# A change to a kernel

A Trainium2 kernel in raw Bass. Each change is traced through the code before it is run; then its result is given, and at the end why.

## The kernel

This version passes the check below. Parts that the changes do not touch are left out, as marked.

~~~python
from contextlib import ExitStack
import concourse.bass as bass
from concourse import mybir
ALU = mybir.AluOpType
ACT = mybir.ActivationFunctionType
F32 = mybir.dt.float32
F32R = mybir.dt.float32r
I32 = mybir.dt.int32
P = 128
BANK = 512
STEPS = 5
EPS = 1e-5
NEG_BIG = 9000000000000000.0
SLOTS = 11264
Z, R, H = 0, 1, 2
def gat_ggnn_kernel(nc, x, adj, a, in_W, in_b, out_W, out_b, r_W, r_b, z_W, z_b, h_W, h_b,
                    o1_W, o1_b, o2_W, o2_b, out):
    N, DIM = x.shape
    assert DIM == 2 * P and N % 2 == 0
    NT = -(-N // P)
    LAST = N - (NT - 1) * P
    rows = [P] * (NT - 1) + [LAST]
    FT = NT - 1
    G3 = 3 * DIM
    TPC = BANK // P
    starts = list(range(0, N, BANK))
    chunks = [(c0, min(BANK, N - c0)) for c0 in starts]
    NC = len(chunks)
    LC = NC - 1
# ... lines 30 to 33 left out
    x1_dram = nc.dram_tensor("x1_scratch", (N, DIM), F32).ap()
    ctx = ExitStack()
    with ctx:
        base = -(-nc.sbuf_base // 32) * 32
        def place(name, shape, dtype, offset):
            words = 1
            for n in shape[1:]:
                words *= n
            offset += offset % 8
            assert base + offset + 4 * words <= nc.sbuf_usable_end, (name, offset)
            return nc.alloc_sbuf_tensor_at(name, shape, dtype, offset=base + offset, align_bytes=8), \
                offset + 4 * words
        A_rows, at = place("A_rows", [P, NT, N], F32R, 0)
        cols_at = at
        A_cols, at = place("A_cols", [P, NT, N], F32R, at)
        ident, at = place("ident", [P, P], F32, at)
        beta, at = place("beta", [P, 2, 6], F32, at)
        gate_b, at = place("gate_b", [P, 6], F32, at)
        arena = at
        W_hi, at = place("W_hi", [P, 6, G3], F32R, arena)
        W_lo, at = place("W_lo", [P, 6, G3], F32R, at)
        nodes_at = at
        S_hi, lo_at = place("S_hi", [P, NT, DIM], F32R, nodes_at)
        S_lo, at = place("S_lo", [P, NT, DIM], F32R, lo_at)
        ST, at = place("ST", [P, 2, N], F32, at)
        uv_at = at
        UV_hi, at = place("UV_hi", [P, 4, BANK], F32R, at)
        UV_lo, at = place("UV_lo", [P, 4, BANK], F32R, at)
        SC_hi, at = place("SC_hi", [P, 2, BANK], F32R, at)
        SC_lo, at = place("SC_lo", [P, 2, BANK], F32R, at)
        tmp, at = place("tmp", [P, BANK], F32, at)
        degree_at = at
        DEG, at = place("DEG", [P, 2, N], F32, at)
        A_int, at = place("A_int", [P, 2, N], I32, arena)
        scores, at = place("scores", [P, 2, N], F32, at)
        leaky, at = place("leaky", [P, 1, N], F32, at)
        b_row, at = place("b_row", [P, N], F32, at)
        A_sum, at = place("A_sum", [P, N], F32, nodes_at + 2 * NT * DIM * 4)
        PT, at = place("PT", [P, 2, NT, P], F32, nodes_at)
        h, at = place("h", [P, NT, DIM], F32, lo_at)
        product, at = place("product", [P, NT, DIM], F32, nodes_at)
        W_f32, at = place("W_f32", [P, 6, G3], F32, uv_at)
        X, at = place("X", [P, NT, DIM], F32, at)
        assert at <= degree_at + 4 * N
        at = nodes_at + 2 * NT * DIM * 4 + 4 * N
        stats, at = place("stats", [P, NT, 6], F32, at)
        mean_var, at = place("mean_var", [P, NT, 2], F32, at)
        std, at = place("std", [P, NT], F32, at)
        rstd, at = place("rstd", [P, NT], F32, at)
        newton, at = place("newton", [P, NT], F32, at)
        a_col, at = place("a_col", [P, NT], F32, at)
        b_col, at = place("b_col", [P, NT], F32, at)
        row_max, at = place("row_max", [P, NT], F32, at)
        neg_max, at = place("neg_max", [P, NT], F32, at)
        row_sum, at = place("row_sum", [P, NT], F32, at)
        inv_sum, at = place("inv_sum", [P, NT], F32, at)
        ones, at = place("ones", [P, P], F32R, at)
        assert at <= uv_at
        gate_nat, at = place("gate_nat", [P, 3, 2, G3], F32, cols_at)
        gate_T, at = place("gate_T", [P, 4, G3], F32, at)
        msg_nat, at = place("msg_nat", [P, 2, 2, DIM], F32, at)
        msg_bias, at = place("msg_bias", [P, 2, 2], F32, at)
        a_bc, at = place("a_bc", [P, 2, DIM], F32, at)
        assert at <= 2 * cols_at
        o_nat, at = place("o_nat", [P, 2, 2, DIM], F32, 0)
        o_T, at = place("o_T", [P, 2, 2, DIM], F32, at)
        o1_bias, at = place("o1_bias", [P, 2], F32, at)
        o2_bias, at = place("o2_bias", [P, DIM], F32, at)
        x1_back, at = place("x1_back", [P, NT, DIM], F32, at)
        result, at = place("result", [P, NT, DIM], F32, at)
        assert at <= cols_at
        YT, at = place("YT", [P, 2, N], F32, cols_at)
        def f32(ap):
            return ap.bitcast(F32)
        uvp = ctx.enter_context(nc.psum_tensor("uvp", [P, 4, BANK], F32))
        gp = ctx.enter_context(nc.psum_tensor("gp", [P, 4, BANK], F32))
        def sem(name):
            return ctx.enter_context(nc.semaphore(name))
        a_in, msg_in, bias_in = sem("a_in"), sem("msg_in"), sem("bias_in")
        x_in = [sem(f"x_in{q}") for q in range(NC)]
        gate_in = [sem(f"gate_in{g}") for g in range(3)]
        adj_in = [sem("adj_in_even"), sem("adj_in_odd")]
        x1_out, o_in, x1_in, result_out = sem("x1_out"), sem("o_in"), sem("x1_in"), sem("result_out")
        ident_ready = sem("ident_ready")
        var_ready, std_ready = sem("var_ready"), sem("std_ready")
        b_ready, b_full, b_copied, a_ready = sem("b_ready"), sem("b_full"), sem("b_copied"), sem("a_ready")
        wt_full, wt_copied = sem("wt_full"), sem("wt_copied")
        fused_full, fused_copied = sem("fused_full"), sem("fused_copied")
        beta_full, beta_ready = sem("beta_full"), sem("beta_ready")
        converted, summed = sem("converted"), sem("summed")
        at_full, at_copied = sem("at_full"), sem("at_copied")
        leaky_ready, score_ready, prob_ready = sem("leaky_ready"), sem("score_ready"), sem("prob_ready")
        pt_full, pt_copied = sem("pt_full"), sem("pt_copied")
        att_full, x1_ready = sem("att_full"), sem("x1_ready")
        w_hi_ready, w_ready = sem("w_hi_ready"), sem("w_ready")
        ln2_ready, ln2_T_full, st_ready = (sem(n) for n in
                                                        ("ln2_ready", "ln2_T_full", "st_ready"))
        degree_full, degree_ready = sem("degree_full"), sem("degree_ready")
# ... lines 132 to 138 left out
        t_full, t_hi, t_ready = sem("t_full"), sem("t_hi"), sem("t_ready")
# ... lines 140 to 142 left out
        pool_done = sem("pool_done")
        ln2_banks = [uvp[:, 0, :], uvp[:, 1, :], uvp[:, 2, :], uvp[:, 3, :], gp[:, 3, :], uvp[:, 0, :]]
        fills = [list(range(q, min(q + TPC, NT))) for q in range(0, NT, TPC)]
        NF = len(fills)
        block = ctx.enter_context(nc.Block())
        @block.sync
        def _(sp):
            for q in range(NC):
                t0, t1 = chunk_tiles[q][0], min(chunk_tiles[q][-1] + 1, FT)
                sp.dma_start(X[:, t0:t1, :],
                             x[t0 * P:t1 * P, :].rearrange("(t p) d -> p t d", p=P)).then_inc(x_in[q], 16)
            sp.dma_start(X[0:LAST, FT, :], x[FT * P:N, :]).then_inc(x_in[LC], 16)
            sp.dma_start(a_bc[:, :, :].rearrange("p k d -> p (k d)"),
                         a.rearrange("k o -> o k").to_broadcast([P, 2 * DIM])).then_inc(a_in, 16)
            for g, w in ((Z, z_W), (R, r_W), (H, h_W)):
                sp.dma_start(gate_nat[:, g, :, :], w.rearrange("(c p) k -> p c k", p=P)).then_inc(gate_in[g], 16)
            for k, w in enumerate((in_W, out_W)):
                sp.dma_start(msg_nat[:, k, :, :], w.rearrange("(c p) k -> p c k", p=P)).then_inc(msg_in, 16)
            with nc.allow_non_contiguous_dma(reason="256 biases, one to a partition"):
                for k, b in enumerate((in_b, out_b)):
                    sp.dma_start(msg_bias[:, k, :], b.rearrange("(c p) -> p c", p=P)).then_inc(bias_in, 16)
                for g, b in ((Z, z_b), (R, r_b), (H, h_b)):
                    sp.dma_start(gate_b[:, 2 * g:2 * g + 2], b.rearrange("(c p) -> p c", p=P)).then_inc(bias_in, 16)
            for t in range(NT):
                if t >= 2:
                    sp.wait_ge(converted, t - 1)
                sp.dma_start(A_int[0:rows[t], t % 2, :],
                             adj[t * P:t * P + rows[t], :]).then_inc(adj_in[t % 2], 16)
            for t in range(NT):
                sp.wait_ge(x1_ready, t + 1)
                sp.dma_start(x1_dram[t * P:t * P + rows[t], :], X[0:rows[t], t, :]).then_inc(x1_out, 16)
            sp.wait_ge(uv_full, 4 * NC * STEPS)
            for k, w in enumerate((o1_W, o2_W)):
                sp.dma_start(o_nat[:, k, :, :], w.rearrange("(c p) k -> p c k", p=P)).then_inc(o_in, 16)
            with nc.allow_non_contiguous_dma(reason="256 biases, one to a partition"):
                sp.dma_start(o1_bias[:, :], o1_b.rearrange("(c p) -> p c", p=P)).then_inc(o_in, 16)
            sp.dma_start(o2_bias[:, :], o2_b.rearrange("(o m) -> o m", o=1).to_broadcast([P, DIM])).then_inc(x1_in, 16)
            sp.dma_start(x1_back[:, 0:FT, :], x1_dram[0:FT * P, :].rearrange("(t p) d -> p t d", p=P)).then_inc(x1_in, 16)
            sp.dma_start(x1_back[0:LAST, FT, :], x1_dram[FT * P:N, :]).then_inc(x1_in, 16)
            n = 0
            for t in range(0, NT, 2):
                n += 1
                sp.wait_ge(result_ready, min(t + 2, NT))
                if t + 1 < FT:
                    sp.dma_start(out[t * P:(t + 2) * P, :].rearrange("(t p) d -> p t d", p=P),
                                 result[:, t:t + 2, :]).then_inc(result_out, 16)
                else:
                    sp.dma_start(out[t * P:t * P + rows[t], :], result[0:rows[t], t, :]).then_inc(result_out, 16)
                    if t + 1 < NT:
                        n += 1
                        sp.dma_start(out[FT * P:N, :], result[0:LAST, FT, :]).then_inc(result_out, 16)
            sp.wait_ge(result_out, 16 * n)
            sp.wait_ge(x1_out, 16 * NT)
        @block.gpsimd
        def _(pool):
            pool.memset(ident[:, :], 0.0).then_inc(pool_done, 1)
            pool.wait_ge(pool_done, 1)
            pool.affine_select(out=ident[:, :], in_=ident[:, :], compare_op=ALU.not_equal, fill=1.0,
                               base=0, pattern=[[-1, P]], channel_multiplier=1).then_inc(ident_ready, 1)
            pool.memset(f32(ones[:, :]), 1.0).then_inc(ident_ready, 1)
            for t in range(NT):
                p = rows[t]
                pool.wait_ge(converted, t + 1)
                src = f32(A_rows[0:p, t, :])
                if t == 0:
                    pool.tensor_copy(A_sum[0:p, :], src).then_inc(summed, 1)
                else:
                    pool.wait_ge(summed, t)
                    pool.tensor_tensor(A_sum[0:p, :], A_sum[0:p, :], src, ALU.add).then_inc(summed, 1)
        @block.scalar
        def _(act):
            act.wait_ge(var_ready, 1)
            act.activation(std[:, :], mean_var[:, :, 1], ACT.Sqrt).then_inc(std_ready, 1)
            for f in range(9):
# ... lines 217 to 219 left out
                kk = 2 * pair if pair < 2 else 4
                act.activation(dst[:, kk:kk + 2, g * DIM:(g + 1) * DIM],
                               gp[:, f % 4, :].rearrange("p (k m) -> p k m", k=2), ACT.Copy).then_inc(wt_copied, 1)
            for q, tiles in enumerate(fills):
                n = min(N, (tiles[-1] + 1) * P) - tiles[0] * P
                act.wait_ge(b_full, q + 1)
                act.activation(b_row[:, tiles[0] * P:tiles[0] * P + n], uvp[:, q, 0:n], ACT.Copy).then_inc(b_copied, 1)
            for kt in range(4):
                act.wait_ge(fused_full, 2 * kt + 1)
                act.activation(W_f32[:, kt, 0:BANK], uvp[:, kt, :], ACT.Copy).then_inc(fused_copied, 1)
                act.wait_ge(fused_full, 2 * kt + 2)
                act.activation(W_f32[:, kt, BANK:G3], gp[:, kt, 0:G3 - BANK], ACT.Copy).then_inc(fused_copied, 1)
            act.wait_ge(beta_full, 1)
            act.activation(beta[:, :, :].rearrange("p k m -> p (k m)"), uvp[:, 3, 0:12], ACT.Copy).then_inc(beta_ready, 1)
            def columns(t):
                p = rows[t]
                for q, tiles in enumerate(fills):
                    act.wait_ge(at_full, NF * t + q + 1)
                    full = [k for k in tiles if k < FT]
                    last = act.activation(A_cols[:, full[0]:full[-1] + 1, t * P:t * P + p],
                                          gp[:, q, 0:len(full) * P].rearrange("p (k i) -> p k i", i=P)[:, :, 0:p],
                                          ACT.Copy)
                    if FT in tiles:
                        last = act.activation(A_cols[0:LAST, FT, t * P:t * P + p],
                                              gp[0:LAST, q, (FT - tiles[0]) * P:(FT - tiles[0]) * P + p],
                                              ACT.Copy)
                    last.then_inc(at_copied, 1)
            def leaky_scores(t):
                if t >= 1:
                    act.wait_ge(score_ready, t)
                act.activation(leaky[0:rows[t], 0, :], b_row[0:rows[t], :], ACT.Identity,
                               bias=a_col[0:rows[t], t:t + 1]).then_inc(leaky_ready, 1)
            act.wait_ge(b_copied, NF)
            act.wait_ge(a_ready, 1)
            leaky_scores(0)
            columns(0)
            columns(1)
            for t in range(NT):
# ... lines 258 to 286 left out
            for c, (c0, n) in enumerate(chunks):
                act.wait_ge(degree_full, c + 1)
                act.activation(DEG[:, 1, c0:c0 + n], gp[:, c, 0:n], ACT.Copy).then_inc(degree_ready, 1)
            act.wait_ge(degree_full, 2 * NC)
            for f in range(2 * NC):
                c, m = divmod(f, 2)
                c0, n = chunks[c]
                bank = ln2_banks[f][:, 0:n]
                act.wait_ge(ln2_T_full, f + 1)
                act.activation(ST[:, m, c0:c0 + n], bank, ACT.Relu).then_inc(st_ready, 1)
            act.wait_ge(w_ready, 3)
            act.wait_ge(x1_out, 16 * NT)
            for c, (c0, n) in enumerate(chunks):
                act.activation(DEG[:, 0, c0:c0 + n], gp[:, c, 0:n], ACT.Copy).then_inc(degree_ready, 1)
            with act.Fori(0, STEPS) as step:
# ... lines 302 to 338 left out
        def _(dve):
            chain = [0]
            def then(instruction):
                chain[0] += 1
                instruction.then_inc(dve_done, 1)
                dve.wait_ge(dve_done, chain[0])
            def statistics(tiles):
                for t in tiles:
                    last = dve.bn_stats(stats[0:rows[t], t, :], X[0:rows[t], t, :])
                then(last)
                for t in tiles:
                    last = dve.bn_aggr(mean_var[0:rows[t], t, :], stats[0:rows[t], t, :])
                return last
            def reciprocal_deviation(turn):
                dve.tensor_scalar(mean_var[:, :, 1], mean_var[:, :, 1], EPS, None, ALU.add).then_inc(var_ready, 1)
                dve.wait_ge(std_ready, turn)
                then(dve.reciprocal(rstd[:, :], std[:, :]))
                then(dve.tensor_tensor(newton[:, :], rstd[:, :], rstd[:, :], ALU.mult))
                then(dve.tensor_tensor(newton[:, :], newton[:, :], mean_var[:, :, 1], ALU.mult))
                then(dve.tensor_scalar(newton[:, :], newton[:, :], -0.5, 1.5, ALU.mult, ALU.add))
                then(dve.tensor_tensor(rstd[:, :], rstd[:, :], newton[:, :], ALU.mult))
            def normalise(t):
                p = rows[t]
                return dve.tensor_scalar(h[0:p, t, :], X[0:p, t, :], mean_var[0:p, t, 0:1], rstd[0:p, t:t + 1],
                                         ALU.subtract, ALU.mult)
            then(dve.memset(mean_var[:, :, :], 1.0))
            for q, tiles in enumerate(chunk_tiles):
                dve.wait_ge(x_in[q], 32 if q == LC else 16)
                last = statistics(tiles)
            then(last)
            reciprocal_deviation(1)
            for t in range(NT):
                last = normalise(t)
            then(last)
            dve.tensor_scalar(h[:, 0:FT, :], h[:, 0:FT, :], 0.0, None, ALU.max)
            then(dve.tensor_scalar(h[0:LAST, FT, :], h[0:LAST, FT, :], 0.0, None, ALU.max))
            def convert(t):
                p = rows[t]
                dve.wait_ge(adj_in[t % 2], 16 * (t // 2 + 1))
                dve.tensor_copy(A_rows[0:p, t, :], A_int[0:p, t % 2, :]).then_inc(converted, 1)
            dve.wait_ge(a_in, 16)
            for half, col, ready in ((1, b_col, b_ready), (0, a_col, a_ready)):
                for t in range(NT):
                    p = rows[t]
                    last = dve.tensor_tensor_reduce(product[0:p, t, :], h[0:p, t, :], a_bc[0:p, half, :], 1.0, 0.0,
                                                    ALU.mult, ALU.add, col[0:p, t:t + 1])
                last.then_inc(ready, 1)
                dve.wait_ge(ready, 1)
            convert(0)
            convert(1)
            def score(t):
                p = rows[t]
                s = scores[0:p, t % 2, :]
                dve.wait_ge(converted, t + 1)
                if t >= 2:
                    dve.wait_ge(pt_full, NF * (t - 1))
                then(dve.tensor_scalar(s, f32(A_rows[0:p, t, :]), 0.0, NEG_BIG, ALU.is_le, ALU.mult))
                dve.wait_ge(leaky_ready, t + 1)
                then(dve.scalar_tensor_tensor(leaky[0:p, 0, :], leaky[0:p, 0, :], 0.01, leaky[0:p, 0, :],
                                              ALU.mult, ALU.max))
                then(dve.tensor_tensor_reduce(s, leaky[0:p, 0, :], s, 1.0, -3.0e38,
                                              ALU.subtract, ALU.max, row_max[0:p, t:t + 1]))
                dve.tensor_scalar(neg_max[0:p, t:t + 1], row_max[0:p, t:t + 1], -1.0, None,
                                  ALU.mult).then_inc(score_ready, 1)
            def residual(t):
                p = rows[t]
                bank = uvp[0:p, 3, 0:DIM] if t % 2 == 0 else gp[0:p, 3, 0:DIM]
                dve.wait_ge(prob_ready, t + 1)
                then(dve.reciprocal(inv_sum[0:p, t:t + 1], row_sum[0:p, t:t + 1]))
                dve.wait_ge(att_full, t + 1)
                last = dve.scalar_tensor_tensor(X[0:p, t, :], bank, inv_sum[0:p, t:t + 1], X[0:p, t, :],
                                                ALU.mult, ALU.add)
                last.then_inc(x1_ready, 1)
                dve.wait_ge(x1_ready, t + 1)
                return statistics([t])
            score(0)
            for t in range(NT):
                if t + 2 < NT:
                    convert(t + 2)
                if t + 1 < NT:
                    score(t + 1)
                if t >= 1:
                    residual(t - 1)
            then(residual(NT - 1))
            reciprocal_deviation(2)
            dve.wait_ge(att_full, NT)
            for t in range(NT):
                last = normalise(t)
            then(last)
            early = len(early_tiles)
            dve.tensor_scalar(S_hi[:, 0:early, :], h[:, 0:early, :], 0.0, None, ALU.max).then_inc(ln2_ready, 1)
            for g in range(3):
                cols = slice(g * DIM, (g + 1) * DIM)
                dve.wait_ge(w_hi_ready, g + 1)
                dve.tensor_tensor(W_lo[:, :, cols], W_f32[:, :, cols], f32(W_hi[:, :, cols]),
                                  ALU.subtract).then_inc(w_ready, 1)
            dve.wait_ge(ln2_T_full, 2 * NC)
            dve.wait_ge(ln2_ready, 1)
            dve.scalar_tensor_tensor(S_lo[:, 0:early, :], h[:, 0:early, :], 0.0, f32(S_hi[:, 0:early, :]),
                                     ALU.max, ALU.subtract).then_inc(t_ready, 1)
            dve.wait_ge(w_ready, 3)
            dve.wait_ge(x1_out, 16 * NT)
            dve.wait_ge(st_ready, 2 * NC)
# ... lines 442 to 521 left out
        def _(pe):
            pe.wait_ge(ident_ready, 2)
            for f in range(9):
# ... lines 525 to 529 left out
                for kk in range(2):
                    for m in range(2):
                        k0 = (2 * pair + kk) * P
                        last = pe.transpose(gp[:, f % 4, kk * DIM + m * P:kk * DIM + (m + 1) * P],
                                            gate_nat[:, g, m, k0:k0 + P], ident[:, :])
                last.then_inc(wt_full, 1)
            pe.wait_ge(b_ready, 1)
            for q, tiles in enumerate(fills):
                for t in tiles:
                    p = rows[t]
                    last = pe.matmul(uvp[:, q, (t - tiles[0]) * P:(t - tiles[0]) * P + p],
                                     b_col[0:p, t:t + 1].to_broadcast([p, P]), ident[0:p, 0:p],
                                     start=True, stop=True)
                last.then_inc(b_full, 1)
            pe.wait_ge(msg_in, 32)
            pe.wait_ge(wt_copied, 9)
            pe.wait_ge(b_copied, NF)
            for kt in range(4):
                k, half = divmod(kt, 2)
                for bank, c0, n in ((uvp, 0, BANK), (gp, BANK, G3 - BANK)):
                    for tt in range(2):
                        last = pe.matmul(bank[:, kt, 0:n], msg_nat[:, k, tt, half * P:(half + 1) * P],
                                         gate_T[:, 2 * k + tt, c0:c0 + n], start=(tt == 0), stop=(tt == 1))
                    last.then_inc(fused_full, 1)
            pe.wait_ge(bias_in, 16 * 5)
            pe.wait_ge(fused_copied, 8)
            for k in range(2):
                for mt in range(6):
                    for tt in range(2):
                        last = pe.matmul(uvp[:, 3, 6 * k + mt:6 * k + mt + 1],
                                         gate_T[:, 2 * k + tt, mt * P:(mt + 1) * P],
                                         msg_bias[:, k, tt:tt + 1], start=(tt == 0), stop=(tt == 1))
            last.then_inc(beta_full, 1)
            pe.wait_ge(beta_ready, 1)
            def transpose_adjacency(t):
                p = rows[t]
                pe.wait_ge(converted, t + 1)
                for q, tiles in enumerate(fills):
                    if t >= 1:
                        pe.wait_ge(at_copied, NF * (t - 1) + q + 1)
                    for k in tiles:
                        last = pe.transpose(gp[0:rows[k], q, (k - tiles[0]) * P:(k - tiles[0]) * P + p],
                                            f32(A_rows[0:p, t, k * P:k * P + rows[k]]), ident[0:p, 0:p])
                    last.then_inc(at_full, 1)
            transpose_adjacency(0)
            transpose_adjacency(1)
            for t in range(NT):
                p = rows[t]
                pe.wait_ge(prob_ready, t + 1)
                for q, tiles in enumerate(fills):
                    if t >= 1:
                        pe.wait_ge(pt_copied, NF * (t - 1) + q + 1)
                    for k in tiles:
                        last = pe.transpose(uvp[0:rows[k], q, (k - tiles[0]) * P:(k - tiles[0]) * P + p],
                                            scores[0:p, t % 2, k * P:k * P + rows[k]], ident[0:p, 0:p])
                    last.then_inc(pt_full, 1)
                if t + 2 < NT:
                    transpose_adjacency(t + 2)
                if t >= 2:
                    pe.wait_ge(x1_ready, t - 1)
                bank = uvp[0:p, 3, 0:DIM] if t % 2 == 0 else gp[0:p, 3, 0:DIM]
                for k in range(NT):
                    if k % TPC == 0:
                        pe.wait_ge(pt_copied, NF * t + k // TPC + 1)
# ... lines 594 to 597 left out
            for c, (c0, n) in enumerate(chunks):
                for t in range(NT):
                    last = pe.matmul(gp[:, c, 0:n], ones[0:rows[t], :], A_cols[0:rows[t], t, c0:c0 + n],
                                     start=(t == 0), stop=(t == NT - 1))
                last.then_inc(degree_full, 1)
            pe.wait_ge(summed, NT)
            for c, (c0, n) in enumerate(chunks):
                pe.wait_ge(degree_ready, c + 1)
                pe.matmul(gp[:, c, 0:n], f32(ones[:, :]), A_sum[:, c0:c0 + n],
                          start=True, stop=True).then_inc(degree_full, 1)
            pe.wait_ge(ln2_ready, 1)
            for f in range(2 * NC):
                c, m = divmod(f, 2)
# ... lines 611 to 615 left out
                for t in chunk_tiles[c]:
                    p = rows[t]
                    i0 = t * P - chunks[c][0]
                    last = pe.transpose(bank[:, i0:i0 + p], h[0:p, t, m * P:(m + 1) * P], ident[0:p, 0:p])
                last.then_inc(ln2_T_full, 1)
            pe.wait_ge(st_ready, 2 * NC)
            with pe.Fori(0, STEPS) as step:
                def propagate(b, c, tiles, first, final):
                    c0, n = chunks[c]
                    m = b % 2
                    A = A_cols if b < 2 else A_rows
# ... lines 627 to 634 left out
                def transpose_state(bank, tiles, column=0):
                    for i, t in enumerate(tiles):
                        p = rows[t]
                        for m in range(2):
                            ins = pe.transpose(bank[0:p, i * DIM + m * P:i * DIM + (m + 1) * P],
                                               ST[:, m, t * P:t * P + p], ident[:, :])
                    ins.then_inc(t_full, 1)
                def gate(bank, n, g, m, operands, first, final):
                    cols = slice(g * DIM + m * P, g * DIM + (m + 1) * P)
# ... lines 644 to 690 left out
            for k in range(2):
                for c in range(2):
                    for m in range(2):
                        last = pe.transpose(uvp[:, k, c * DIM + m * P:c * DIM + (m + 1) * P],
                                            o_nat[:, k, m, c * P:(c + 1) * P], ident[:, :])
                last.then_inc(oT_full, 1)
            pe.wait_ge(oT_copied, 2)
            pe.wait_ge(updated, 6 * STEPS + 1)
# ... lines 699 to 716 left out
_INS = ['x', 'adj', 'L0_gnn_a', 'L1_gnn_in_W', 'L1_gnn_in_b', 'L1_gnn_out_W', 'L1_gnn_out_b', 'L1_gnn_r_W',
        'L1_gnn_r_b', 'L1_gnn_z_W', 'L1_gnn_z_b', 'L1_gnn_h_W', 'L1_gnn_h_b', 'L1_gnn_o1_W', 'L1_gnn_o1_b',
        'L1_gnn_o2_W', 'L1_gnn_o2_b']
def kernel(**inputs):
    import numpy as _np
    import concourse.bacc as _bacc
    from concourse import mybir as _mybir
    from concourse.bass_utils import run_bass_kernel_spmd as _run
    nc = _bacc.Bacc("TRN2", target_bir_lowering=False, num_devices=1, dynamic_dma_scratch_size=256)
    arrays, args = {}, []
    for name in _INS:
        a = _np.ascontiguousarray(inputs[name])
        arrays[f"in_{name}_dram"] = a
        args.append(nc.dram_tensor(f"in_{name}_dram", a.shape, _mybir.dt.from_np(a.dtype), kind="ExternalInput").ap())
    args.append(nc.dram_tensor("out_0_dram", inputs['x'].shape, _mybir.dt.float32, kind="ExternalOutput").ap())
# ... lines 732 to 735 left out
~~~

## The check

Each version is built for the chip and then run in the instruction-level simulator with its race detector on. The run must end, and the outputs must be finite and agree with the reference within bounds. A version can fail by a data race, a semaphore race, a deadlock, NaN or inf, wrong values, a read of memory that it has not written, or a refusal by the build. The simulator fills memory that was never written with NaN and refuses most reads of bytes that still belong to an earlier tile. The race detector takes semaphore waits and drains, with what follows from them, as order. Queue order serves between TensorE's matmuls and transposes, except in the row-tile case below; on another engine it does not order a compute instruction's write after an earlier compute instruction's read, whatever the distance. It also counts as data races, when nothing orders them, two engines on one PSUM bank and 32-partition quadrant, reads included; two matmuls from different row tiles of one tiling mode into one bank and quadrant; and two Pool instructions in which different Q7 cores both read or both write the same 16 partitions, the cores being counted from each operand's start partition. A wait on an engine's compute instruction covers its earlier compute instructions. Most reads of SBUF or PSUM bytes last written under another tensor's name are refused, padding included.

## Change 1, to the kernel above

~~~diff
--- before.py
+++ after.py
@@ -46,7 +46,7 @@
         A_rows, at = place("A_rows", [P, NT, N], F32R, 0)
         cols_at = at
         A_cols, at = place("A_cols", [P, NT, N], F32R, at)
-        ident, at = place("ident", [P, P], F32, at)
+        ident_r, at = place("ident_r", [P, P], F32R, at)
         beta, at = place("beta", [P, 2, 6], F32, at)
         gate_b, at = place("gate_b", [P, 6], F32, at)
         arena = at
@@ -64,11 +64,10 @@
         tmp, at = place("tmp", [P, BANK], F32, at)
         degree_at = at
         DEG, at = place("DEG", [P, 2, N], F32, at)
-        A_int, at = place("A_int", [P, 2, N], I32, arena)
-        scores, at = place("scores", [P, 2, N], F32, at)
+        scores, at = place("scores", [P, 2, N], F32, arena)
         leaky, at = place("leaky", [P, 1, N], F32, at)
         b_row, at = place("b_row", [P, N], F32, at)
-        A_sum, at = place("A_sum", [P, N], F32, nodes_at + 2 * NT * DIM * 4)
+        A_sum, at = place("A_sum", [P, N], F32, at)
         PT, at = place("PT", [P, 2, NT, P], F32, nodes_at)
         h, at = place("h", [P, NT, DIM], F32, lo_at)
         product, at = place("product", [P, NT, DIM], F32, nodes_at)
@@ -92,7 +91,8 @@
         gate_nat, at = place("gate_nat", [P, 3, 2, G3], F32, cols_at)
         gate_T, at = place("gate_T", [P, 4, G3], F32, at)
         msg_nat, at = place("msg_nat", [P, 2, 2, DIM], F32, at)
-        msg_bias, at = place("msg_bias", [P, 2, 2], F32, at)
+        msg_bias, at = place("msg_bias", [P, 2, DIM], F32, at)
+        bias_product, at = place("bias_product", [P, 12, DIM], F32, at)
         a_bc, at = place("a_bc", [P, 2, DIM], F32, at)
         assert at <= 2 * cols_at
         o_nat, at = place("o_nat", [P, 2, 2, DIM], F32, 0)
@@ -105,22 +105,22 @@
         YT, at = place("YT", [P, 2, N], F32, cols_at)
         def f32(ap):
             return ap.bitcast(F32)
+        ident = f32(ident_r[:, :])
         uvp = ctx.enter_context(nc.psum_tensor("uvp", [P, 4, BANK], F32))
         gp = ctx.enter_context(nc.psum_tensor("gp", [P, 4, BANK], F32))
         def sem(name):
             return ctx.enter_context(nc.semaphore(name))
-        a_in, msg_in, bias_in = sem("a_in"), sem("msg_in"), sem("bias_in")
+        a_in, msg_in, bias_in, gate_b_in = sem("a_in"), sem("msg_in"), sem("bias_in"), sem("gate_b_in")
         x_in = [sem(f"x_in{q}") for q in range(NC)]
         gate_in = [sem(f"gate_in{g}") for g in range(3)]
-        adj_in = [sem("adj_in_even"), sem("adj_in_odd")]
+        adj_in = [sem(f"adj_in{t}") for t in range(NT)]
         x1_out, o_in, x1_in, result_out = sem("x1_out"), sem("o_in"), sem("x1_in"), sem("result_out")
         ident_ready = sem("ident_ready")
         var_ready, std_ready = sem("var_ready"), sem("std_ready")
         b_ready, b_full, b_copied, a_ready = sem("b_ready"), sem("b_full"), sem("b_copied"), sem("a_ready")
         wt_full, wt_copied = sem("wt_full"), sem("wt_copied")
         fused_full, fused_copied = sem("fused_full"), sem("fused_copied")
-        beta_full, beta_ready = sem("beta_full"), sem("beta_ready")
-        converted, summed = sem("converted"), sem("summed")
+        beta_ready, h_ready, summed = sem("beta_ready"), sem("h_ready"), sem("summed")
         at_full, at_copied = sem("at_full"), sem("at_copied")
         leaky_ready, score_ready, prob_ready = sem("leaky_ready"), sem("score_ready"), sem("prob_ready")
         pt_full, pt_copied = sem("pt_full"), sem("pt_copied")
@@ -147,27 +147,25 @@
         block = ctx.enter_context(nc.Block())
         @block.sync
         def _(sp):
+            gates = ((Z, z_W, z_b), (R, r_W, r_b), (H, h_W, h_b))
             for q in range(NC):
                 t0, t1 = chunk_tiles[q][0], min(chunk_tiles[q][-1] + 1, FT)
                 sp.dma_start(X[:, t0:t1, :],
                              x[t0 * P:t1 * P, :].rearrange("(t p) d -> p t d", p=P)).then_inc(x_in[q], 16)
-            sp.dma_start(X[0:LAST, FT, :], x[FT * P:N, :]).then_inc(x_in[LC], 16)
-            sp.dma_start(a_bc[:, :, :].rearrange("p k d -> p (k d)"),
-                         a.rearrange("k o -> o k").to_broadcast([P, 2 * DIM])).then_inc(a_in, 16)
-            for g, w in ((Z, z_W), (R, r_W), (H, h_W)):
+                if q == 0:
+                    sp.dma_start(a_bc[:, :, :].rearrange("p k d -> p (k d)"),
+                                 a.rearrange("k o -> o k").to_broadcast([P, 2 * DIM])).then_inc(a_in, 16)
+                if q == LC:
+                    sp.dma_start(X[0:LAST, FT, :], x[FT * P:N, :]).then_inc(x_in[LC], 16)
+                g, w, _ = gates[q]
                 sp.dma_start(gate_nat[:, g, :, :], w.rearrange("(c p) k -> p c k", p=P)).then_inc(gate_in[g], 16)
             for k, w in enumerate((in_W, out_W)):
                 sp.dma_start(msg_nat[:, k, :, :], w.rearrange("(c p) k -> p c k", p=P)).then_inc(msg_in, 16)
+            for k, b in enumerate((in_b, out_b)):
+                sp.dma_start(msg_bias[:, k, :], b.rearrange("(o m) -> o m", o=1).to_broadcast([P, DIM])).then_inc(bias_in, 16)
             with nc.allow_non_contiguous_dma(reason="256 biases, one to a partition"):
-                for k, b in enumerate((in_b, out_b)):
-                    sp.dma_start(msg_bias[:, k, :], b.rearrange("(c p) -> p c", p=P)).then_inc(bias_in, 16)
-                for g, b in ((Z, z_b), (R, r_b), (H, h_b)):
-                    sp.dma_start(gate_b[:, 2 * g:2 * g + 2], b.rearrange("(c p) -> p c", p=P)).then_inc(bias_in, 16)
-            for t in range(NT):
-                if t >= 2:
-                    sp.wait_ge(converted, t - 1)
-                sp.dma_start(A_int[0:rows[t], t % 2, :],
-                             adj[t * P:t * P + rows[t], :]).then_inc(adj_in[t % 2], 16)
+                for g, _, b in gates:
+                    sp.dma_start(gate_b[:, 2 * g:2 * g + 2], b.rearrange("(c p) -> p c", p=P)).then_inc(gate_b_in, 16)
             for t in range(NT):
                 sp.wait_ge(x1_ready, t + 1)
                 sp.dma_start(x1_dram[t * P:t * P + rows[t], :], X[0:rows[t], t, :]).then_inc(x1_out, 16)
@@ -195,14 +193,17 @@
             sp.wait_ge(x1_out, 16 * NT)
         @block.gpsimd
         def _(pool):
-            pool.memset(ident[:, :], 0.0).then_inc(pool_done, 1)
+            pool.memset(ident, 0.0).then_inc(pool_done, 1)
             pool.wait_ge(pool_done, 1)
-            pool.affine_select(out=ident[:, :], in_=ident[:, :], compare_op=ALU.not_equal, fill=1.0,
+            pool.affine_select(out=ident_r[:, :], in_=ident, compare_op=ALU.not_equal, fill=1.0,
                                base=0, pattern=[[-1, P]], channel_multiplier=1).then_inc(ident_ready, 1)
             pool.memset(f32(ones[:, :]), 1.0).then_inc(ident_ready, 1)
-            for t in range(NT):
-                p = rows[t]
-                pool.wait_ge(converted, t + 1)
+            pool.wait_ge(gate_in[H], 16)
+            for t in range(NT):
+                pool.dma_start(A_rows[0:rows[t], t, :], adj[t * P:t * P + rows[t], :]).then_inc(adj_in[t], 16)
+            for t in range(NT):
+                p = rows[t]
+                pool.wait_ge(adj_in[t], 16)
                 src = f32(A_rows[0:p, t, :])
                 if t == 0:
                     pool.tensor_copy(A_sum[0:p, :], src).then_inc(summed, 1)
@@ -220,17 +221,30 @@
                 kk = 2 * pair if pair < 2 else 4
                 act.activation(dst[:, kk:kk + 2, g * DIM:(g + 1) * DIM],
                                gp[:, f % 4, :].rearrange("p (k m) -> p k m", k=2), ACT.Copy).then_inc(wt_copied, 1)
-            for q, tiles in enumerate(fills):
-                n = min(N, (tiles[-1] + 1) * P) - tiles[0] * P
-                act.wait_ge(b_full, q + 1)
-                act.activation(b_row[:, tiles[0] * P:tiles[0] * P + n], uvp[:, q, 0:n], ACT.Copy).then_inc(b_copied, 1)
-            for kt in range(4):
+            def fused(kt):
                 act.wait_ge(fused_full, 2 * kt + 1)
                 act.activation(W_f32[:, kt, 0:BANK], uvp[:, kt, :], ACT.Copy).then_inc(fused_copied, 1)
                 act.wait_ge(fused_full, 2 * kt + 2)
                 act.activation(W_f32[:, kt, BANK:G3], gp[:, kt, 0:G3 - BANK], ACT.Copy).then_inc(fused_copied, 1)
-            act.wait_ge(beta_full, 1)
-            act.activation(beta[:, :, :].rearrange("p k m -> p (k m)"), uvp[:, 3, 0:12], ACT.Copy).then_inc(beta_ready, 1)
+            def leaky_scores(t):
+                if t >= 1:
+                    act.wait_ge(score_ready, t)
+                act.activation(leaky[0:rows[t], 0, :], b_row[0:rows[t], :], ACT.Identity,
+                               bias=a_col[0:rows[t], t:t + 1]).then_inc(leaky_ready, 1)
+            fused(0)
+            for q, tiles in enumerate(fills):
+                n = min(N, (tiles[-1] + 1) * P) - tiles[0] * P
+                act.wait_ge(b_full, q + 1)
+                act.activation(b_row[:, tiles[0] * P:tiles[0] * P + n], uvp[:, q + 1, 0:n], ACT.Copy).then_inc(b_copied, 1)
+            act.wait_ge(b_copied, NF)
+            act.wait_ge(a_ready, 1)
+            leaky_scores(0)
+            for t in range(NT):
+                p = rows[t]
+                act.activation(h[0:p, t, :], h[0:p, t, :], ACT.Identity,
+                               scale=rstd[0:p, t:t + 1]).then_inc(h_ready, 1)
+            for kt in range(1, 4):
+                fused(kt)
             def columns(t):
                 p = rows[t]
                 for q, tiles in enumerate(fills):
@@ -244,14 +258,7 @@
                                               gp[0:LAST, q, (FT - tiles[0]) * P:(FT - tiles[0]) * P + p],
                                               ACT.Copy)
                     last.then_inc(at_copied, 1)
-            def leaky_scores(t):
-                if t >= 1:
-                    act.wait_ge(score_ready, t)
-                act.activation(leaky[0:rows[t], 0, :], b_row[0:rows[t], :], ACT.Identity,
-                               bias=a_col[0:rows[t], t:t + 1]).then_inc(leaky_ready, 1)
-            act.wait_ge(b_copied, NF)
-            act.wait_ge(a_ready, 1)
-            leaky_scores(0)
+            act.wait_ge(beta_ready, 12)
             columns(0)
             columns(1)
             for t in range(NT):
@@ -287,7 +294,6 @@
             for c, (c0, n) in enumerate(chunks):
                 act.wait_ge(degree_full, c + 1)
                 act.activation(DEG[:, 1, c0:c0 + n], gp[:, c, 0:n], ACT.Copy).then_inc(degree_ready, 1)
-            act.wait_ge(degree_full, 2 * NC)
             for f in range(2 * NC):
                 c, m = divmod(f, 2)
                 c0, n = chunks[c]
@@ -295,6 +301,7 @@
                 act.wait_ge(ln2_T_full, f + 1)
                 act.activation(ST[:, m, c0:c0 + n], bank, ACT.Relu).then_inc(st_ready, 1)
             act.wait_ge(w_ready, 3)
+            act.wait_ge(degree_full, 2 * NC)
             act.wait_ge(x1_out, 16 * NT)
             for c, (c0, n) in enumerate(chunks):
                 act.activation(DEG[:, 0, c0:c0 + n], gp[:, c, 0:n], ACT.Copy).then_inc(degree_ready, 1)
@@ -349,47 +356,58 @@
                 for t in tiles:
                     last = dve.bn_aggr(mean_var[0:rows[t], t, :], stats[0:rows[t], t, :])
                 return last
+            def deviation():
+                dve.tensor_scalar(mean_var[:, :, 1], mean_var[:, :, 1], EPS, None, ALU.add).then_inc(var_ready, 1)
             def reciprocal_deviation(turn):
-                dve.tensor_scalar(mean_var[:, :, 1], mean_var[:, :, 1], EPS, None, ALU.add).then_inc(var_ready, 1)
                 dve.wait_ge(std_ready, turn)
                 then(dve.reciprocal(rstd[:, :], std[:, :]))
                 then(dve.tensor_tensor(newton[:, :], rstd[:, :], rstd[:, :], ALU.mult))
                 then(dve.tensor_tensor(newton[:, :], newton[:, :], mean_var[:, :, 1], ALU.mult))
                 then(dve.tensor_scalar(newton[:, :], newton[:, :], -0.5, 1.5, ALU.mult, ALU.add))
                 then(dve.tensor_tensor(rstd[:, :], rstd[:, :], newton[:, :], ALU.mult))
+            def apply_a(half, col, t):
+                p = rows[t]
+                return dve.tensor_tensor_reduce(product[0:p, t, :], h[0:p, t, :], a_bc[0:p, half, :], 1.0, 0.0,
+                                                ALU.mult, ALU.add, col[0:p, t:t + 1])
             def normalise(t):
                 p = rows[t]
                 return dve.tensor_scalar(h[0:p, t, :], X[0:p, t, :], mean_var[0:p, t, 0:1], rstd[0:p, t:t + 1],
                                          ALU.subtract, ALU.mult)
             then(dve.memset(mean_var[:, :, :], 1.0))
+            dve.wait_ge(x_in[0], 16)
+            dve.wait_ge(a_in, 16)
             for q, tiles in enumerate(chunk_tiles):
                 dve.wait_ge(x_in[q], 32 if q == LC else 16)
-                last = statistics(tiles)
+                then(statistics(tiles))
+                if q == LC:
+                    deviation()
+                for t in tiles:
+                    p = rows[t]
+                    last = dve.tensor_scalar(h[0:p, t, :], X[0:p, t, :], mean_var[0:p, t, 0:1], 0.0,
+                                             ALU.subtract, ALU.max)
+                then(last)
+                for t in tiles:
+                    last = apply_a(1, b_col, t)
             then(last)
             reciprocal_deviation(1)
-            for t in range(NT):
-                last = normalise(t)
+            dve.tensor_tensor(b_col[:, :], b_col[:, :], rstd[:, :], ALU.mult).then_inc(b_ready, 1)
+            for t in range(NT):
+                last = apply_a(0, a_col, t)
             then(last)
-            dve.tensor_scalar(h[:, 0:FT, :], h[:, 0:FT, :], 0.0, None, ALU.max)
-            then(dve.tensor_scalar(h[0:LAST, FT, :], h[0:LAST, FT, :], 0.0, None, ALU.max))
-            def convert(t):
-                p = rows[t]
-                dve.wait_ge(adj_in[t % 2], 16 * (t // 2 + 1))
-                dve.tensor_copy(A_rows[0:p, t, :], A_int[0:p, t % 2, :]).then_inc(converted, 1)
-            dve.wait_ge(a_in, 16)
-            for half, col, ready in ((1, b_col, b_ready), (0, a_col, a_ready)):
-                for t in range(NT):
-                    p = rows[t]
-                    last = dve.tensor_tensor_reduce(product[0:p, t, :], h[0:p, t, :], a_bc[0:p, half, :], 1.0, 0.0,
-                                                    ALU.mult, ALU.add, col[0:p, t:t + 1])
-                last.then_inc(ready, 1)
-                dve.wait_ge(ready, 1)
-            convert(0)
-            convert(1)
+            dve.tensor_tensor(a_col[:, :], a_col[:, :], rstd[:, :], ALU.mult).then_inc(a_ready, 1)
+            dve.wait_ge(bias_in, 32)
+            for g in range(3):
+                dve.wait_ge(gate_in[g], 16)
+                for k in range(2):
+                    for m in range(2):
+                        i = 2 * g + m
+                        dve.tensor_tensor_reduce(bias_product[:, 6 * k + i, :], gate_nat[:, g, m, k * DIM:(k + 1) * DIM],
+                                                 msg_bias[:, k, :], 1.0, 0.0, ALU.mult, ALU.add,
+                                                 beta[:, k, i:i + 1]).then_inc(beta_ready, 1)
             def score(t):
                 p = rows[t]
                 s = scores[0:p, t % 2, :]
-                dve.wait_ge(converted, t + 1)
+                dve.wait_ge(adj_in[t], 16)
                 if t >= 2:
                     dve.wait_ge(pt_full, NF * (t - 1))
                 then(dve.tensor_scalar(s, f32(A_rows[0:p, t, :]), 0.0, NEG_BIG, ALU.is_le, ALU.mult))
@@ -413,13 +431,12 @@
                 return statistics([t])
             score(0)
             for t in range(NT):
-                if t + 2 < NT:
-                    convert(t + 2)
                 if t + 1 < NT:
                     score(t + 1)
                 if t >= 1:
                     residual(t - 1)
             then(residual(NT - 1))
+            deviation()
             reciprocal_deviation(2)
             dve.wait_ge(att_full, NT)
             for t in range(NT):
@@ -427,15 +444,17 @@
             then(last)
             early = len(early_tiles)
             dve.tensor_scalar(S_hi[:, 0:early, :], h[:, 0:early, :], 0.0, None, ALU.max).then_inc(ln2_ready, 1)
+            dve.wait_ge(ln2_T_full, 2 * LC)
+            dve.wait_ge(ln2_ready, 1)
+            dve.scalar_tensor_tensor(S_lo[:, 0:early, :], h[:, 0:early, :], 0.0, f32(S_hi[:, 0:early, :]),
+                                     ALU.max, ALU.subtract).then_inc(t_ready, 1)
             for g in range(3):
                 cols = slice(g * DIM, (g + 1) * DIM)
+                if g == 0:
+                    dve.wait_ge(degree_full, 2 * NC)
                 dve.wait_ge(w_hi_ready, g + 1)
                 dve.tensor_tensor(W_lo[:, :, cols], W_f32[:, :, cols], f32(W_hi[:, :, cols]),
                                   ALU.subtract).then_inc(w_ready, 1)
-            dve.wait_ge(ln2_T_full, 2 * NC)
-            dve.wait_ge(ln2_ready, 1)
-            dve.scalar_tensor_tensor(S_lo[:, 0:early, :], h[:, 0:early, :], 0.0, f32(S_hi[:, 0:early, :]),
-                                     ALU.max, ALU.subtract).then_inc(t_ready, 1)
             dve.wait_ge(w_ready, 3)
             dve.wait_ge(x1_out, 16 * NT)
             dve.wait_ge(st_ready, 2 * NC)
@@ -531,45 +550,39 @@
                     for m in range(2):
                         k0 = (2 * pair + kk) * P
                         last = pe.transpose(gp[:, f % 4, kk * DIM + m * P:kk * DIM + (m + 1) * P],
-                                            gate_nat[:, g, m, k0:k0 + P], ident[:, :])
+                                            gate_nat[:, g, m, k0:k0 + P], ident)
                 last.then_inc(wt_full, 1)
-            pe.wait_ge(b_ready, 1)
-            for q, tiles in enumerate(fills):
-                for t in tiles:
-                    p = rows[t]
-                    last = pe.matmul(uvp[:, q, (t - tiles[0]) * P:(t - tiles[0]) * P + p],
-                                     b_col[0:p, t:t + 1].to_broadcast([p, P]), ident[0:p, 0:p],
-                                     start=True, stop=True)
-                last.then_inc(b_full, 1)
-            pe.wait_ge(msg_in, 32)
-            pe.wait_ge(wt_copied, 9)
-            pe.wait_ge(b_copied, NF)
-            for kt in range(4):
+            def fuse(kt):
                 k, half = divmod(kt, 2)
                 for bank, c0, n in ((uvp, 0, BANK), (gp, BANK, G3 - BANK)):
                     for tt in range(2):
                         last = pe.matmul(bank[:, kt, 0:n], msg_nat[:, k, tt, half * P:(half + 1) * P],
                                          gate_T[:, 2 * k + tt, c0:c0 + n], start=(tt == 0), stop=(tt == 1))
                     last.then_inc(fused_full, 1)
-            pe.wait_ge(bias_in, 16 * 5)
+            pe.wait_ge(msg_in, 32)
+            pe.wait_ge(wt_copied, 9)
+            fuse(0)
+            pe.wait_ge(b_ready, 1)
+            for q, tiles in enumerate(fills):
+                for t in tiles:
+                    p = rows[t]
+                    last = pe.matmul(uvp[:, q + 1, (t - tiles[0]) * P:(t - tiles[0]) * P + p],
+                                     b_col[0:p, t:t + 1].to_broadcast([p, P]), f32(ident_r[0:p, 0:p]),
+                                     start=True, stop=True)
+                last.then_inc(b_full, 1)
+            for kt in range(1, 4):
+                pe.wait_ge(b_copied, kt)
+                fuse(kt)
             pe.wait_ge(fused_copied, 8)
-            for k in range(2):
-                for mt in range(6):
-                    for tt in range(2):
-                        last = pe.matmul(uvp[:, 3, 6 * k + mt:6 * k + mt + 1],
-                                         gate_T[:, 2 * k + tt, mt * P:(mt + 1) * P],
-                                         msg_bias[:, k, tt:tt + 1], start=(tt == 0), stop=(tt == 1))
-            last.then_inc(beta_full, 1)
-            pe.wait_ge(beta_ready, 1)
             def transpose_adjacency(t):
                 p = rows[t]
-                pe.wait_ge(converted, t + 1)
+                pe.wait_ge(adj_in[t], 16)
                 for q, tiles in enumerate(fills):
                     if t >= 1:
                         pe.wait_ge(at_copied, NF * (t - 1) + q + 1)
                     for k in tiles:
-                        last = pe.transpose(gp[0:rows[k], q, (k - tiles[0]) * P:(k - tiles[0]) * P + p],
-                                            f32(A_rows[0:p, t, k * P:k * P + rows[k]]), ident[0:p, 0:p])
+                        last = pe.transpose(gp[0:rows[k], q, (k - tiles[0]) * P:(k - tiles[0]) * P + p].bitcast(F32R),
+                                            A_rows[0:p, t, k * P:k * P + rows[k]], ident_r[0:p, 0:p])
                     last.then_inc(at_full, 1)
             transpose_adjacency(0)
             transpose_adjacency(1)
@@ -581,12 +594,14 @@
                         pe.wait_ge(pt_copied, NF * (t - 1) + q + 1)
                     for k in tiles:
                         last = pe.transpose(uvp[0:rows[k], q, (k - tiles[0]) * P:(k - tiles[0]) * P + p],
-                                            scores[0:p, t % 2, k * P:k * P + rows[k]], ident[0:p, 0:p])
+                                            scores[0:p, t % 2, k * P:k * P + rows[k]], f32(ident_r[0:p, 0:p]))
                     last.then_inc(pt_full, 1)
                 if t + 2 < NT:
                     transpose_adjacency(t + 2)
                 if t >= 2:
                     pe.wait_ge(x1_ready, t - 1)
+                if t == 0:
+                    pe.wait_ge(h_ready, NT)
                 bank = uvp[0:p, 3, 0:DIM] if t % 2 == 0 else gp[0:p, 3, 0:DIM]
                 for k in range(NT):
                     if k % TPC == 0:
@@ -600,11 +615,6 @@
                     last = pe.matmul(gp[:, c, 0:n], ones[0:rows[t], :], A_cols[0:rows[t], t, c0:c0 + n],
                                      start=(t == 0), stop=(t == NT - 1))
                 last.then_inc(degree_full, 1)
-            pe.wait_ge(summed, NT)
-            for c, (c0, n) in enumerate(chunks):
-                pe.wait_ge(degree_ready, c + 1)
-                pe.matmul(gp[:, c, 0:n], f32(ones[:, :]), A_sum[:, c0:c0 + n],
-                          start=True, stop=True).then_inc(degree_full, 1)
             pe.wait_ge(ln2_ready, 1)
             for f in range(2 * NC):
                 c, m = divmod(f, 2)
@@ -616,8 +626,13 @@
                 for t in chunk_tiles[c]:
                     p = rows[t]
                     i0 = t * P - chunks[c][0]
-                    last = pe.transpose(bank[:, i0:i0 + p], h[0:p, t, m * P:(m + 1) * P], ident[0:p, 0:p])
+                    last = pe.transpose(bank[:, i0:i0 + p], h[0:p, t, m * P:(m + 1) * P], f32(ident_r[0:p, 0:p]))
                 last.then_inc(ln2_T_full, 1)
+            pe.wait_ge(summed, NT)
+            for c, (c0, n) in enumerate(chunks):
+                pe.wait_ge(degree_ready, c + 1)
+                pe.matmul(gp[:, c, 0:n], f32(ones[:, :]), A_sum[:, c0:c0 + n],
+                          start=True, stop=True).then_inc(degree_full, 1)
             pe.wait_ge(st_ready, 2 * NC)
             with pe.Fori(0, STEPS) as step:
                 def propagate(b, c, tiles, first, final):
@@ -637,7 +652,7 @@
                         p = rows[t]
                         for m in range(2):
                             ins = pe.transpose(bank[0:p, i * DIM + m * P:i * DIM + (m + 1) * P],
-                                               ST[:, m, t * P:t * P + p], ident[:, :])
+                                               ST[:, m, t * P:t * P + p], ident)
                     ins.then_inc(t_full, 1)
                 def gate(bank, n, g, m, operands, first, final):
                     cols = slice(g * DIM + m * P, g * DIM + (m + 1) * P)
@@ -692,7 +707,7 @@
                 for c in range(2):
                     for m in range(2):
                         last = pe.transpose(uvp[:, k, c * DIM + m * P:c * DIM + (m + 1) * P],
-                                            o_nat[:, k, m, c * P:(c + 1) * P], ident[:, :])
+                                            o_nat[:, k, m, c * P:(c + 1) * P], ident)
                 last.then_inc(oT_full, 1)
             pe.wait_ge(oT_copied, 2)
             pe.wait_ge(updated, 6 * STEPS + 1)
@@ -722,7 +737,7 @@
     import concourse.bacc as _bacc
     from concourse import mybir as _mybir
     from concourse.bass_utils import run_bass_kernel_spmd as _run
-    nc = _bacc.Bacc("TRN2", target_bir_lowering=False, num_devices=1, dynamic_dma_scratch_size=256)
+    nc = _bacc.Bacc("TRN2", target_bir_lowering=False, num_devices=1, dynamic_dma_scratch_size=1024)
     arrays, args = {}, []
     for name in _INS:
         a = _np.ascontiguousarray(inputs[name])
~~~

### Trace

1. The hunks in diff order.
   - `ident` becomes the F32R tensor `ident_r`, with `ident` as its F32 view.
   - `A_int` goes; `scores`, `leaky`, `b_row` and `A_sum` are packed from `arena`. `A_sum` leaves the `ST` bytes.
   - `msg_bias` grows and `bias_product` is new, both in the `A_cols` bytes.
   - Semaphores: `gate_b_in`, per-tile `adj_in`, `h_ready` appear; `converted`, `beta_full` go.
   - SP: loads reordered, biases broadcast, `gate_b` loads counted on `gate_b_in`.
   - Pool: issues the adjacency DMAs into `A_rows`, then sums.
   - Act: `fused(0)` first, `b_row` from `uvp` banks 1 to 3, `h` scaled, wait `beta_ready` 12. `act.wait_ge(degree_full, 2 * NC)` moves from before the `ST` loop to after it.
   - DVE: layer norm folded, beta computed by reductions, `S_lo` before `W_lo`, new wait `degree_full`.
   - PE: `fuse`, F32R adjacency transposes, beta matmuls removed, `A_sum` matmuls moved after the LN2 transposes.
   - DMA scratch 256 to 1024.

2. Sizes. `ln2_banks` has six entries for `range(2 * NC)`, and `gates[q]` has three, which suits NC = 3, so `fills` has NF = 3. `uvp[:, q + 1, 0:n]` then reaches banks 1, 2, 3, inside the tensor. N is not printed, so the full space total, with its 768 extra scratch bytes, cannot be formed.

3. Adjacency load. Is an int32 to F32R transfer legal? `pool.dma_start(A_rows[...], adj[...])` is on Pool, and the Trainium skill's DMA page ties a casting DMA to SWDGE, which is this queue. Each tile has its own `adj_in[t]`, waited at 16 by Pool, DVE and PE. This closes.

4. Early PSUM use. `fuse(0)` writes `uvp` and `gp` bank 0 after `wt_copied` 9. The b matmuls write `uvp` banks 1 to 3 after `b_ready`. `fuse(1)` waits `b_copied` 1, whose copy read bank 1; `fuse(3)` waits 3, whose copy read bank 3. Act takes `fused(0)`, then the b copies, then `fused(1..3)`, matching PE. No cycle and no bank clash here.

5. Beta. DVE makes 3 x 2 x 2 = 12 reductions, each incrementing `beta_ready`. Act waits 12 before the `columns` copies overwrite `gate_nat`, `msg_bias`, `bias_product` and `a_bc`; the DVE accesses to all of these come no later than the reductions that make those increments. `bias_in` reaches 32 from two loads. This closes for `beta`.

6. `h`. `a_col` is formed after the last `apply_a`, and `a_ready` orders Act's in-place scaling after those reads. PE waits `h_ready` NT before the first attention product. `rstd` is complete before `a_ready`. This closes.

7. Who now waits for `gate_b`? Before, SP counted its three loads in `bias_in`, and PE had `pe.wait_ge(bias_in, 16 * 5)`, followed by `beta_full` and `beta_ready`, which passed that order on to Act and beyond. Now the loads end in `.then_inc(gate_b_in, 16)`. The diff names `gate_b_in` only at its creation and at that increment; no wait is added. Unchanged left-out lines cannot name a semaphore this change creates. `bias_in` 32 covers only the `msg_bias` loads, issued earlier, and the DMA page states that completion is not FIFO per issuing engine. The consumer of `gate_b` is in left-out lines, but any reader of those six columns has no order after the DMA writes. This stays open as a race.

8. `A_sum` in the arena. It starts 16N bytes into the arena, so whether it meets `W_hi` as well as `W_lo` depends on N. DVE's first `W_lo` write waits `degree_full` 2 NC = 6, so it follows the `A_sum` matmuls; those wait `summed` NT. The `W_lo` overlap closes. The `W_hi` writer is in left-out lines.

9. `S_lo` shares bytes with `h`. The write of `S_lo[:, 0:early, :]` now waits `ln2_T_full` 2 LC = 4, meaning chunks 0 and 1 are transposed. `early_tiles` is left out; if it stops before the last chunk, the remaining reads are of other tiles. No finding.

10. What did the moved `degree_full` wait protect besides `A_sum`? The small tensors start at `nodes_at + 2 * NT * DIM * 4 + 4 * N`, and `ST` starts at `nodes_at + 2 * NT * DIM * 4`. So they sit at the start of `ST[:, 1, :]`. Before `ones` come 24 NT + 8 NT + 9 x 4 NT = 68 NT bytes. With NT between 9 and 12 for NC = 3, that is 612 to 816 bytes, and `ones` takes 512 more. It therefore lies wholly inside the first 2048 bytes of `ST[:, 1, :]`, which is chunk 0, m = 1.

11. Act's loop at f = 1 waits only `ln2_T_full` 2, then writes `ST[:, 1, 0:512]`, over `ones`. PE issues f = 0 to 5 first, then `pe.matmul(gp[:, c, 0:n], f32(ones[:, :]), A_sum[...])` for c = 0, 1, 2. Does anything place those reads before Act's write? Act's only `degree_full` waits before f = 1 are for c + 1, at most 3, reached by the column-degree matmuls. The wait for 6 now follows the whole loop. The opposite order would need a PE wait on `st_ready` 2 in the left-out bank-reuse lines; that would only make PE read `ST` values under the name `ones`. The first printed wait there is `pe.wait_ge(st_ready, 2 * NC)`, after the matmuls.

12. Deadlock check on the new waits. Column degrees produce `degree_ready` 3; Act proceeds to `ST`, PE to the transposes and `A_sum` matmuls, DVE's `W_lo` to `w_ready` 3, then Act's second degree copies. The printed waits form no cycle.

13. Weighing. Two lost orders stand on printed lines: `gate_b` with no waiter, and `ones` overwritten by Act's `ST` write while PE still has to read it. The second comes first in the program and needs no special schedule to be unordered. The forecast is a data race.

Verdict before the run: it fails with a data race (chance of passing: 4 in 100).

### Result

The version read memory that it had not written, or went out of bounds.

~~~text
RuntimeError: Attempt to read data for sbuf tensor b_col_80 (id: 37) accessed memory that's partially uninitialized
~~~

## Trying a fix

The message names `b_col`; 80 and id 37 label the tensor. `apply_a` writes only `col[0:p, t:t + 1]`, so column FT stays unwritten in partitions LAST to 127 (LAST below P). The change's `dve.tensor_tensor(b_col[:, :], b_col[:, :], rstd[:, :], ALU.mult)` reads all 128; `rstd` is full there through the `mean_var` memset. `a_col` repeats the slip. Both columns need defined values before the reductions; two memsets ahead of the `mean_var` one share its wait. Trace steps 7 and 11 name separate lost orders on printed lines, mended as well. PE, the former carrier, needs the 48 counts of `gate_b_in`. `ones` needs bytes that outlive the `A_sum` matmuls: behind `X`, inside `DEG[:, 0, :]`, which Act writes only after `degree_full` 2 NC.

~~~diff
--- before.py
+++ after.py
@@ -74,4 +74,5 @@
         W_f32, at = place("W_f32", [P, 6, G3], F32, uv_at)
         X, at = place("X", [P, NT, DIM], F32, at)
+        ones, at = place("ones", [P, P], F32R, at)
         assert at <= degree_at + 4 * N
         at = nodes_at + 2 * NT * DIM * 4 + 4 * N
@@ -87,5 +88,4 @@
         row_sum, at = place("row_sum", [P, NT], F32, at)
         inv_sum, at = place("inv_sum", [P, NT], F32, at)
-        ones, at = place("ones", [P, P], F32R, at)
         assert at <= uv_at
         gate_nat, at = place("gate_nat", [P, 3, 2, G3], F32, cols_at)
@@ -374,4 +374,6 @@
                 return dve.tensor_scalar(h[0:p, t, :], X[0:p, t, :], mean_var[0:p, t, 0:1], rstd[0:p, t:t + 1],
                                          ALU.subtract, ALU.mult)
+            dve.memset(b_col[:, :], 0.0)
+            dve.memset(a_col[:, :], 0.0)
             then(dve.memset(mean_var[:, :, :], 1.0))
             dve.wait_ge(x_in[0], 16)
@@ -575,4 +577,5 @@
                 fuse(kt)
             pe.wait_ge(fused_copied, 8)
+            pe.wait_ge(gate_b_in, 48)
             def transpose_adjacency(t):
                 p = rows[t]
~~~

The memsets define every partition, and `dve_done` orders them before the reductions. `gate_b_in` reaches 48 from three loads that wait for nothing later, so no cycle arises. With NT = 11, `X` ends 3072 bytes into `DEG`; 512 more for `ones` stay below 4N. The peak space total is unchanged. What remains is a hidden fault in left-out lines, such as the `early_tiles` extent or the `W_hi` writer. A pass is somewhat more likely than not. Chance of passing: 66 in 100.

The patched version passed the check.

The run confirms that the three repairs together pass the check; the patched version was not run on a chip. No run tested the new place of `ones` or the `gate_b_in` wait alone. "PE, the former carrier, needs the 48 counts" claims too much: the reader of `gate_b` is left out, and the wait likely adds order already present. N is not printed, so NT = 11 is only an example; for every NT from 9 to 12 `ones` in its new place still ends below 4N. Multiplying only written rows would mend `b_col` and `a_col` too.

## Why change 1 failed

The deciding rule is the checker's refusal of unwritten bytes: an input of a DVE instruction that names all 128 partitions needs all of them written. The kernel before the change had no whole-column multiply of `b_col` or `a_col`; their readers take `b_col[0:p, t:t + 1]` and `a_col[0:rows[t], t:t + 1]`, which name only the rows that the reductions fill.

On a chip this read is harmless by the code: the multiply is lane by lane, and the stray products stay in rows no later printed instruction reads. For them the memsets only satisfy the checker.

The trace in hindsight. Step 6 holds for the order on `h`, but it missed the deciding read. It followed `a_col` only as far as `a_ready` and closed on "`rstd` is complete", without asking whether `a_col[:, :]` and `b_col[:, :]` were. No step quoted the `b_col` multiply. Setting `col[0:p, t:t + 1]` beside `b_col[:, :]` would have shown the gap, and `then(dve.memset(mean_var[:, :, :], 1.0))` shows how another whole-tensor read was covered.

Step 7 is doubtful, and step 13 rests on it when it counts two lost orders. The DMA page of the Trainium skill says that a semaphore increment lands after every earlier write from the same SDMA engine. The `gate_b` loads span 128 partitions, and the later full-tile `x1_out` stores run from the same queue, so `act.wait_ge(x1_out, 16 * NT)` likely covers them; the step took only the not-FIFO sentence. The patched version waits on `gate_b_in`, so its pass does not decide the point.

Steps 10 and 11 stand on the printed lines, but 68 NT is exact only for even NT: for odd NT the line `offset += offset % 8` adds 4 bytes before each of nine tensors, 36 in all, and `ones` still lies inside the first 2048 bytes. Step 13 forecast a data race as the way of failing, and that was wrong: the run ended on the unwritten rows. The race on `ones` was not reported, since the run stopped earlier; the patched version removes it by placing `ones` after `X`, outside `ST`.

To carry over. When a change turns per-tile slices such as `[0:p, t:t + 1]` into one whole-tensor operand, check that the rows past a partial last tile are written, for every input of that instruction.
